# A change to a kernel

A Trainium2 kernel in raw Bass. Each change is traced through the code before it is run; then its result is given, and at the end why.

## The inputs

From the reference program:

~~~python
kernel_name = 'mk_adj_ffn_d1_adj_r2_e8e964'
~~~

The reference program's inputs, by name, type and shape:

~~~text
x: float32 [32, 256, 128]
adj: float32 [32, 256, 256]
nodemask: float32 [32, 256]
L0_gnn_W: float32 [128, 128]
L0_gnn_b: float32 [128]
L0_gnn_a1: float32 [128]
L0_gnn_a2: float32 [128]
L0_gnn_att_b: float32 []
L0_ffn_gate_w: float32 [128, 16]
L0_ffn_gate_b: float32 [16]
L0_ffn_w1: float32 [16, 128, 256]
L0_ffn_b1: float32 [16, 256]
L0_ffn_w2: float32 [16, 256, 128]
L0_ffn_b2: float32 [16, 128]
L0_ffn_gamma: float32 [128]
L0_ffn_beta: float32 [128]
~~~

## The kernel

This version passes the check below. Parts that the changes do not touch are left out, as marked.

~~~python
from contextlib import ExitStack
import concourse.bass as bass
from concourse import mybir
F32 = mybir.dt.float32
BF16 = mybir.dt.bfloat16
I32 = mybir.dt.int32
U32 = mybir.dt.uint32
ALU = mybir.AluOpType
ACT = mybir.ActivationFunctionType
AX = mybir.AxisListType.X
P = 128
D = 128
GRAPHS, NODES = 32, 256
TPG = NODES // P
PAIRS = GRAPHS // 2
RSQRT_BITS = 0x5F3759DF
GUESS_BITS = RSQRT_BITS - (1 << 30) - (1 << 22)
TPP = 2 * TPG
TILES = GRAPHS * TPG
TOKENS = GRAPHS * NODES
XCHUNKS = ((0, 4), (4, 8)) + tuple((lo, lo + 8) for lo in range(8, TILES, 8))
EARLY_X = 3
TPX = max(hi - lo for lo, hi in XCHUNKS)
EXPERTS, HID, TOPK = 16, 256, 2
assert EXPERTS == PAIRS
FC = HID // P
BT = 256
TPB = BT // P
ITEMS = TOKENS * TOPK
FULL = (ITEMS - EXPERTS * (BT - 1)) // BT + 1
TAILS = (ITEMS - FULL * BT) // P + EXPERTS - 1
UNITS = FULL + TAILS
AHEAD = FULL - TAILS
LEAD = 2
ORDER = (tuple(FULL + i for i in range(LEAD)) + tuple(range(AHEAD + LEAD))
         + tuple(b for i in range(LEAD, TAILS) for b in (AHEAD + i, FULL + i)))
assert sorted(ORDER) == list(range(UNITS))
IN_RING = 11
RING = 4
OUT_RING = 8
CAP = TOKENS + P
PAD_ROW = EXPERTS * CAP
RES, TO, WEIGHT = D, 2 * D, 2 * D + 1
RW = 2 * D + 2
HA = D + 2
W2_AT = TPG * HA
GT = 4
GROUPS = TILES // GT
CRING = 4
GOT_RING = 6
STORE_LAG = 3
CBANKS = 4
POOL_X = 5
XROWS = 3
SCATTERS = TPP * TOPK
EPS = 1e-5
def begun(turn, ago=1):
    return not isinstance(turn, int) or turn >= ago
def tiles_of(u):
    return TPB if ORDER[u] < FULL else 1
def sent(u, ring):
    return sum(tiles_of(v) for v in range(u % ring, u + 1, ring))
def valid(pair):
    return not isinstance(pair, int) or 0 <= pair < PAIRS
def build(nc, x, adj, nodemask, gnn_w, gnn_cols, gnn_row, gate_w, gate_b, w1, w2, b1, b2, gamma, beta, out):
    ctx = ExitStack()
    with ctx:
        def sb(name, shape, dt=F32):
            return ctx.enter_context(nc.sbuf_tensor(name, shape, dt))
        def sem(name):
            return ctx.enter_context(nc.semaphore(name))
        sorted_x = nc.dram_tensor("sorted_x", (PAD_ROW + P, RW), F32, kind="Internal").ap()
        b2_even = nc.dram_tensor("b2_even", (EXPERTS, D), F32, kind="Internal").ap()
        token_y = nc.dram_tensor("token_y", (TOKENS * TOPK, D), F32, kind="Internal").ap()
        ident_aug = sb("ident_aug", [P, HA])
        ident = ident_aug[:, 0:P]
        before = sb("before", [P, P], BF16)
# ... lines 78 to 168 left out
        psum = ctx.enter_context(nc.psum_tensor("psum", [P, 8, 512], F32))
        xT_ps, adjT_ps, h_ps, s1_ps, agg_ps, route_ps = (
            psum[:, 0, :], psum[:, 1:3, :], psum[:, 3, :], psum[:, 4, :], psum[:, 5:7, :], psum[:, 7, :])
        agg_v = agg_ps[:, :, 0:TPG * (D + 1)].rearrange("p g (t c) -> p g t c", c=D + 1)
        h_v = h_ps[:, 0:TPG * HA].rearrange("p (t c) -> p t c", c=HA)
        gate_v = route_ps[:, 0:TPP * EXPERTS].rearrange("p (t e) -> p t e", e=EXPERTS)
        rank_v = route_ps[:, TPP * EXPERTS:2 * TPP * EXPERTS].rearrange("p (t e) -> p t e", e=EXPERTS)
        total_v = route_ps[:, 2 * TPP * EXPERTS:(2 * TPP + 1) * EXPERTS]
        sums_v = psum[:, CBANKS + 2, 0:CRING * GT].rearrange("p (q t) -> p q t", t=GT)
        hold_ps = psum[:, CBANKS + 3, :]
        weights_in, consts_in, late_in = sem("weights_in"), sem("consts_in"), sem("late_in")
        w2_in = [sem(f"w2_in{p}") for p in range(2)]
        b2_raw_in, b2_ready, b2_kept = sem("b2_raw_in"), sem("b2_ready"), sem("b2_kept")
        const_done, gate_ready, res_clear = sem("const_done"), sem("gate_ready"), sem("res_clear")
        pool_step, dve_step = sem("pool_step"), sem("dve_step")
        setup_pe, setup_dve = sem("setup_pe"), sem("setup_dve")
        x_in = [sem(f"x_in{c}") for c in range(len(XCHUNKS))]
        adj_in_s = [sem(f"adj_in{p}") for p in range(2)]
        stats1, rstd1_done, rstd1_late, xn_done = sem("stats1"), sem("rstd1_done"), sem("rstd1_late"), sem("xn_done")
        xT_done, xT_copied = sem("xT_done"), sem("xT_copied")
        adjT_g, h_g, s1_done, h_sb_g, sig_g, att_g = (
            sem("adjT_g"), sem("h_g"), sem("s1_done"), sem("h_sb_g"), sem("sig_g"), sem("att_g"))
        agg_g, xmid_done = sem("agg_g"), sem("xmid_done")
        rstd2_done, xn2_done, xrow_done = sem("rstd2_done"), sem("xn2_done"), sem("xrow_done")
        x_kept = sem("x_kept")
        x2T_done, x2T_copied, gate_done = sem("x2T_done"), sem("x2T_copied"), sem("gate_done")
        chosen_done, rank_done, ranks_used, rows_done = (
            sem("chosen_done"), sem("rank_done"), sem("ranks_used"), sem("rows_done"))
        scattered = [sem(f"scattered{p}") for p in range(XROWS)]
        fill_done, table_cols, table_ps, table_done, filled = (
            sem("fill_done"), sem("table_cols"), sem("table_ps"), sem("table_done"), sem("filled"))
        unit_in = [sem(f"unit_in{q}") for q in range(IN_RING)]
        w1_in = [sem(f"w1_in{q}") for q in range(IN_RING)]
        xbT_ps_done, xbT_done, l1_done, hid_done, l2_done, yb_done = (
            sem("xbT_ps_done"), sem("xbT_done"), sem("l1_done"), sem("hid_done"), sem("l2_done"), sem("yb_done"))
        yb_out = [sem(f"yb_out{q}") for q in range(OUT_RING)]
        b1_in, b2_in = sem("b1_in"), sem("b2_in")
        got_in = [sem(f"got_in{q}") for q in range(GOT_RING)]
        summed, square_sums, std_done, z_done, res_done = (
            sem("summed"), sem("square_sums"), sem("std_done"), sem("z_done"), sem("res_done"))
        res_out = [sem(f"res_out{q}") for q in range(CRING)]
        pool_passed, dve_passed, sp_passed = sem("pool_passed"), sem("dve_passed"), sem("sp_passed")
        def free_after(i):
            return 16 * SCATTERS * (i // XROWS)
        x_v = x.rearrange("g (p t) c -> p g (t c)", t=TPG)
        out_v = out.rearrange("g (p t) c -> p g (t c)", t=TPG)
        adj_v = adj.rearrange("g (p t) n -> g p (t n)", t=TPG)
        token_v = token_y.rearrange("(g p t k) c -> p g (t k c)", p=P, t=TPG, k=TOPK)
        block = ctx.enter_context(nc.Block())
        def load_x(engine, c):
            lo, hi = XCHUNKS[c]
            engine.dma_start(xmid[:, lo:hi, :].rearrange("p (g t) c -> p g (t c)", t=TPG), x_v[:, lo // TPG:hi // TPG, :]).then_inc(x_in[c], 16)
        late_from = XCHUNKS[POOL_X][0] // TPP
        def load_w1(engine, u):
            e = engine.value_load(tab[0:1, P + ORDER[u]:P + ORDER[u] + 1], min_val=0, max_val=EXPERTS - 1)
            engine.dma_start(w1_sb[:, u % IN_RING, :], w1[bass.ds(e, 1), :, :].rearrange("a p c -> p (a c)")
                             ).then_inc(w1_in[u % IN_RING], 16)
        @block.sync
        def _(sp):
            for dst, src in ((w_raw[:, :], gnn_w), (vec[:, 0:3], gnn_cols),
                             (h_bias[:, :], gnn_row.rearrange("(a c) -> a c", a=1))):
                sp.dma_start(dst, src).then_inc(weights_in, 16)
            sp.dma_start(mask_rows[:, :], nodemask).then_inc(consts_in, 16)
            def load_adj(i):
                for p in range(2):
                    if begun(i):
                        sp.wait_ge(adjT_g, 2 * i + p - 1)
                    sp.dma_start(adj_in[:, p, :, :].rearrange("p t n -> p (t n)"), adj_v[2 * i + p, :, :]).then_inc(adj_in_s[p], 16)
            def load_w2(e, slot):
                if begun(e, 2):
                    sp.wait_ge(h_g, 2 * e - 2)
                sp.dma_start(w2_raw[:, slot, :], w2[bass.ds(e, 1), :, :].rearrange("a p c -> p (a c)")
                             ).then_inc(w2_in[slot], 16)
            load_adj(0)
            load_w2(0, 0)
            load_x(sp, EARLY_X)
            load_w2(1, 1)
            sp.dma_start(b2_raw, b2).then_inc(b2_raw_in, 16)
            for dst, src in ((gate_w_sb[:, :], gate_w), (gate_last[:, :], gate_w[D - 1, :].partition_broadcast(P)),
                             (gate_b_bc[:, :], gate_b.partition_broadcast(P)),
                             (gamma_bc[:, :], gamma.partition_broadcast(P)),
                             (beta_bc[:, :], beta.partition_broadcast(P))):
                sp.dma_start(dst, src).then_inc(late_in, 16)
            for c in range(EARLY_X + 1, len(XCHUNKS)):
                load_x(sp, c)
            sp.wait_ge(b2_ready, 1)
            sp.dma_start(b2_even, b2_less).then_inc(b2_kept, 16)
            with sp.Fori(1, PAIRS // 2) as j:
                for s in range(2):
                    load_w2(2 * j + s, s)
                    load_adj(2 * j + s - 1)
            load_adj(PAIRS - 1)
            sp.dma_start(b1_sb[:, :, :], b1).then_inc(b1_in, 16)
            sp.wait_ge(b2_kept, 16)
            sp.dma_start(b2_bc[:, :, :], b2_even.partition_broadcast(P)).then_inc(b2_in, 16)
            sp.dma_start(sorted_x[PAD_ROW:PAD_ROW + P, :], pad_rows[:, :]).then_inc(filled, 16)
            sp.wait_ge(fill_done, 1)
            for e in range(0, EXPERTS, 2):
                row = sp.value_load(fill_row[0:1, e:e + 1], min_val=0, max_val=PAD_ROW - P)
                sp.dma_start(sorted_x[bass.ds(row, P), :], pad_rows[:, :]).then_inc(filled, 16)
            sp.wait_ge(table_done, 1)
            def load_unit(u):
                q, n = u % IN_RING, tiles_of(u)
                row = sp.value_load(tab[0:1, ORDER[u]:ORDER[u] + 1], min_val=0, max_val=PAD_ROW + P - n * P)
                if u >= IN_RING:
                    v = u - IN_RING
                    sp.wait_ge(yb_out[v % OUT_RING], 16 * sent(v, OUT_RING))
                    sp.sem_inc(sp_passed, 1)
                sp.dma_start(xb[:, q, 0:n, :], sorted_x[bass.ds(row, n * P), :].rearrange("(p t) c -> p t c", t=n)
                             ).then_inc(unit_in[q], 16)
            sp.wait_ge(filled, 16 * (EXPERTS + 1))
            for slot in range(XROWS):
                sp.wait_ge(scattered[slot], 16 * SCATTERS * len(range(slot, PAIRS, XROWS)))
            sp.sem_inc(sp_passed, 1)
            for u in range(UNITS):
                load_unit(u)
            for u in range(UNITS - OUT_RING, UNITS):
                sp.wait_ge(yb_out[u % OUT_RING], 16 * sent(u, OUT_RING))
            sp.sem_inc(sp_passed, 1)
            def load_group(g):
                q = g % GOT_RING
                if g >= GOT_RING:
                    sp.wait_ge(summed, g - GOT_RING + 1)
                sp.dma_start(got[:, q, :, :, :].rearrange("p (g t) k c -> p g (t k c)", t=TPG),
                             token_v[:, g * GT // TPG:(g + 1) * GT // TPG, :]).then_inc(got_in[q], 16)
            for g in range(GROUPS):
                load_group(g)
            for q in range(CRING):
                sp.wait_ge(res_out[q], 16 * GROUPS // CRING)
        @block.gpsimd
        def _(pool):
            g = nc.gpsimd
            g.memset(ident_aug[:, :], 0.0).then_inc(pool_step, 1)
            g.memset(before[:, :], 1.0).then_inc(pool_step, 1)
            g.memset(pad_rows[:, :], 0.0).then_inc(pool_step, 1)
            g.memset(ones[:, :], 1.0).then_inc(const_done, 1)
            g.memset(ones_f[:, :], 1.0).then_inc(const_done, 1)
            g.memset(neg_half[:, :], -0.5).then_inc(const_done, 1)
            g.memset(eps_t[:, :], EPS).then_inc(const_done, 1)
            g.memset(xnT[:, :], 1.0).then_inc(const_done, 1)
            g.memset(xn2T[:, :], 1.0).then_inc(const_done, 1)
            pool.wait_ge(pool_step, 3)
            g.affine_select(out=ident[:, :], in_=ident[:, :], compare_op=ALU.not_equal, fill=1.0, base=0,
                            pattern=[[-1, P]], channel_multiplier=1).then_inc(const_done, 1)
            g.affine_select(out=before[:, :], in_=before[:, :], compare_op=ALU.is_gt, fill=0.0, base=0,
                            pattern=[[1, P]], channel_multiplier=-1).then_inc(const_done, 1)
            for dst, pattern, base, by_partition in (
                    (iota_e[:, :], [[1, EXPERTS]], 0, 0), (iota_p[:, :], [[0, 1]], 0, 1),
                    (first_row[:, :], [[CAP, EXPERTS]], 0, 0), (result_row[:, :, :].rearrange("p k (g t) -> p k g t", t=TPG),
                     [[1, TOPK], [NODES * TOPK, GRAPHS], [TOPK, TPG]], 0, TPG * TOPK),
                    (unit_of[:, :], [[-FULL, 2]], 0, 1), (pad_rows[:, TO:TO + 1].bitcast(I32), [[0, 1]], ITEMS, 1)):
                g.iota(dst, pattern=pattern, base=base, channel_multiplier=by_partition,
                       allow_small_or_imprecise_dtypes=True).then_inc(const_done, 1)
            def clear_residuals(slot):
                g.memset(xrow[:, slot, 1, :, RES:RES + D], 0.0).then_inc(res_clear, 1)
            def rstd1_of(c):
                lo, hi = XCHUNKS[c]
                pool.wait_ge(stats1, c + 1)
                g.tensor_scalar(rs1[:, lo:hi], mv1[:, lo:hi, 1], EPS, None, ALU.add).then_inc(pool_step, 1)
                g.tensor_scalar(shift1[:, 0, lo:hi], mv1[:, lo:hi, 0], -1.0, None, ALU.mult).then_inc(pool_step, 1)
                pool.wait_ge(pool_step, 3 + 3 * c + 2)
                g.tensor_tensor(rstd1[:, lo:hi], rs1[:, lo:hi], neg_half[:, 0:hi - lo], ALU.pow).then_inc(pool_step, 1)
                pool.wait_ge(pool_step, 3 + 3 * c + 3)
                g.tensor_tensor(shift1[:, 1, lo:hi], shift1[:, 0, lo:hi], rstd1[:, lo:hi], ALU.mult
                                ).then_inc(rstd1_done, (hi - lo) // TPP)
            def scatter(slot):
                for t in range(TPP):
                    for k in range(TOPK):
                        pool.indirect_dma_start(
                            sorted_x, bass.IndirectOffsetOnAxis(ap=rows[:, slot, t, k:k + 1], axis=0),
                            xrow[:, slot, k, t, :], None).then_inc(scattered[slot], 16)
            def turn(i, slot):
                pool.wait_ge(xrow_done, i + 1)
                pool.wait_ge(rows_done, i + 1)
                pool.sem_inc(pool_passed, 1)
                scatter(slot)
            for c in range(POOL_X):
                rstd1_of(c)
                if c < XROWS:
                    clear_residuals(c)
            for i in range(PAIRS):
                turn(i, i % XROWS)
            def send(u):
                q, h = u % IN_RING, u % OUT_RING
                pool.wait_ge(yb_done, u + 1)
                pool.sem_inc(pool_passed, 1)
                for t in range(tiles_of(u)):
                    pool.indirect_dma_start(
                        token_y, bass.IndirectOffsetOnAxis(ap=xb[:, q, t, TO:TO + 1].bitcast(I32), axis=0),
                        yb[:, h, t, :], None, bounds_check=ITEMS - 1, oob_is_err=False).then_inc(yb_out[h], 16)
            for u in range(UNITS):
                send(u)
            def finish(i):
                pool.wait_ge(z_done, i + 1)
                tiles = z[:, i % CRING, :, :]
                g.tensor_tensor(tiles, tiles, xmid[:, i * GT:(i + 1) * GT, :], ALU.add).then_inc(res_done, 1)
# ... lines 365 to 367 left out
        def _(act):
# ... lines 369 to 382 left out
            def transposed2(i):
                act.wait_ge(x2T_done, i + 1)
                if begun(i):
                    act.wait_ge(gate_done, i)
                act.copy(xn2T[0:D - 1, :], xT_ps[0:D - 1, :]).then_inc(x2T_copied, 1)
            def keep(i):
                slot = i % XROWS
                act.wait_ge(res_clear, min(i + 1, XROWS))
                if i >= XROWS:
                    act.wait_ge(scattered[slot], free_after(i))
                act.copy(xrow[:, slot, :, :, TO].bitcast(I32), result_row[:, :, bass.ds(i * TPP, TPP)])
                act.copy(xrow[:, slot, 1, :, 0:D], xn2[:, :, :])
                act.copy(xrow[:, slot, 0, :, 0:2 * D].rearrange("p t (a c) -> p t a c", c=D),
                         xn2[:, :, None, :].broadcast_to([P, TPP, 2, D])).then_inc(x_kept, 1)
            def weigh(i):
                slot = i % XROWS
                act.wait_ge(chosen_done, i + 1)
                for k in range(TOPK):
                    last = act.activation(xrow[:, slot, k, :, WEIGHT], lead[:, :], ACT.Sigmoid, scale=1.0 - 2.0 * k)
                last.then_inc(xrow_done, 1)
            def transposed(i):
                act.wait_ge(xT_done, i + 1)
                if begun(i):
                    act.wait_ge(h_g, 2 * i)
                act.copy(xnT[0:D - 1, :], xT_ps[0:D - 1, :]).then_inc(xT_copied, 1)
            def keep_h(i, p, slot):
                act.wait_ge(h_g, 2 * i + p + 1)
                if begun(i, 2):
                    act.wait_ge(agg_g, 2 * i + p - 3)
                act.copy(h_sb[:, slot, p, :, :], h_v)
                act.copy(w2_sb[:, bass.ds(i, 1), p * D:(p + 1) * D].rearrange("p a c -> p (a c)"), h_ps[:, W2_AT:W2_AT + D]
                         ).then_inc(h_sb_g, 1)
            def sigmoids(i, p, slot):
                if p == 0:
                    act.wait_ge(s1_done, i + 1)
                act.wait_ge(h_sb_g, 2 * i + p + 1)
                if begun(i):
                    act.wait_ge(att_g, 2 * i + p - 1)
                for t in range(TPG):
                    last = act.activation(sig[:, p, t, :], s1_ps[:, p * NODES:(p + 1) * NODES], ACT.Sigmoid,
                                          bias=h_sb[:, slot, p, t, HA - 1:HA])
                last.then_inc(sig_g, 1)
            def norm2(i):
                act.wait_ge(rstd2_done, i + 1)
                if begun(i):
                    act.wait_ge(x2T_done, i)
                    act.wait_ge(x_kept, i)
                for t in range(TPP):
                    last = act.activation(xn2[:, t, :], xmid[:, bass.ds(i * TPP + t, 1), :].rearrange("p a c -> p (a c)"),
                                          ACT.Identity, bias=rs2[:, 1, t:t + 1], scale=rs2[:, 0, t:t + 1])
                last.then_inc(xn2_done, 1)
            def turn(m):
                slot = m % 2
                if valid(m + 1):
                    keep_h(m + 1, 0, 1 - slot)
                if valid(m - 2):
                    transposed2(m - 2)
                if valid(m + 2):
                    norm1(m + 2)
                if valid(m + 1):
                    keep_h(m + 1, 1, 1 - slot)
                    for p in range(2):
                        sigmoids(m + 1, p, 1 - slot)
                if valid(m + 2):
                    transposed(m + 2)
                if valid(m - 2):
                    keep(m - 2)
                    weigh(m - 2)
                if valid(m - 1):
                    norm2(m - 1)
# ... lines 453 to 481 left out
            norm2(1)
            for m in range(3, PAIRS + 2):
                turn(m)
            act.wait_ge(fill_done, 1)
            for e in range(1, EXPERTS, 2):
                row = act.value_load(fill_row[0:1, e:e + 1], min_val=0, max_val=PAD_ROW - P)
                act.dma_start(sorted_x[bass.ds(row, P), :], pad_rows[:, :]).then_inc(filled, 16)
            def relu(u):
                n = tiles_of(u) * P
                e = bass.ds(act.value_load(tab[0:1, P + ORDER[u]:P + ORDER[u] + 1], min_val=0, max_val=EXPERTS - 1), 1)
                act.wait_ge(l1_done, u + 1)
                if u >= RING:
                    act.wait_ge(l2_done, u - RING + 1)
                for c in range(FC):
                    last = act.activation(hid[:, u % RING, c, 0:n], psum[:, 2 + u % 2, c * BT:c * BT + n], ACT.Relu,
                                          bias=b1_sb[:, c, e])
                last.then_inc(hid_done, 1)
# ... lines 499 to 506 left out
            def square(g):
                act.wait_ge(summed, g + 1)
                for t in range(GT):
                    n = g * GT + t
                    if n >= 2:
                        act.wait_ge(square_sums, n - 1)
                    act.activation(squares[:, t % 2, :], psum[:, g % CBANKS, t * D:(t + 1) * D], ACT.Square,
                                   accum_out=sums_v[:, g % CRING, t:t + 1]).then_inc(square_sums, 1)
            def deviation(g):
                q = g % CRING
                act.wait_ge(square_sums, (g + 1) * GT)
                if g >= CRING:
                    act.wait_ge(z_done, g - CRING + 1)
                act.activation(rs3[:, q, 0, :], sums_v[:, q, :], ACT.Sqrt, bias=eps_t[:, :], scale=1.0 / D).then_inc(std_done, 1)
            def store_group(g):
                q = g % CRING
                act.wait_ge(res_done, g + 1)
                act.dma_start(out_v[:, g * GT // TPG:(g + 1) * GT // TPG, :],
                              z[:, q, :, :].rearrange("p (g t) c -> p g (t c)", t=TPG)).then_inc(res_out[q], 16)
# ... lines 526 to 536 left out
        def _(dve):
            v = nc.vector
            steps = [0]
            def step(instruction):
                instruction.then_inc(dve_step, 1)
                steps[0] = steps[0] + 1
                return steps[0]
# ... lines 544 to 555 left out
            def setup_projection():
                dve.wait_ge(setup_pe, 1)
                v.tensor_tensor(h_bias[:, D + 1:D + 2], psum[0:1, 3, 0:1], h_bias[:, D + 1:D + 2], ALU.add
                                ).then_inc(setup_dve, 1)
                dve.wait_ge(setup_pe, 2)
                n = step(v.tensor_copy(mask_t[:, :].rearrange("p (g t) -> p t g", t=TPG),
                                       psum[:, 1, 0:TILES].rearrange("p (t g) -> p t g", t=TPG)))
                v.tensor_copy(u1_bc[:, :], psum[:, 2, 0:P]).then_inc(setup_dve, 1)
                dve.wait_ge(setup_pe, 3)
                v.tensor_copy(w_aug[:, :], psum[:, 0, 0:HA]).then_inc(setup_dve, 1)
                dve.wait_ge(dve_step, n)
                step(v.tensor_tensor(mask_sq[:, :], mask_t[:, :], mask_t[:, :], ALU.mult))
            def setup_b2():
                dve.wait_ge(setup_pe, 4)
                v.tensor_copy(b2_less, psum[0:EXPERTS, 7, 0:D]).then_inc(b2_ready, 1)
            def setup_gate():
                dve.wait_ge(late_in, 16 * 5)
                n = step(v.tensor_tensor(gate_aug[:, 0, :], gate_w_sb[:, :], gate_last[:, :], ALU.subtract))
                dve.wait_ge(dve_step, n)
                v.scalar_tensor_tensor(out=gate_aug[:, 1, :], in0=gate_b_bc[:, :], scalar=ident[:, D - 1:D],
                                       in1=gate_aug[:, 0, :], op0=ALU.mult, op1=ALU.add).then_inc(gate_ready, 1)
            def stats_of(c):
                lo, hi = XCHUNKS[c]
                dve.wait_ge(x_in[c], 16)
                if c:
                    dve.wait_ge(stats1, c)
                for t in range(lo, hi):
                    n = step(v.bn_stats(st1[:, t - lo, :], xmid[:, t, :]))
                dve.wait_ge(dve_step, n)
                for t in range(lo, hi):
                    last = v.bn_aggr(mv1[:, t, :], st1[:, t - lo, :])
                last.then_inc(stats1, 1)
            def attend(i, p, t):
                if t == 0:
                    dve.wait_ge(adjT_g, 2 * i + p + 1)
                    dve.wait_ge(sig_g, 2 * i + p + 1)
                last = v.scalar_tensor_tensor(
                    out=att[:, p, t, :], in0=adjT_ps[:, p, t * NODES:(t + 1) * NODES],
                    scalar=mask_t[:, (2 * i + p) * TPG + t:(2 * i + p) * TPG + t + 1], in1=sig[:, p, t, :], op0=ALU.mult, op1=ALU.mult)
                if t == TPG - 1:
                    last.then_inc(att_g, 1)
            def by_graph(cols, i):
                return cols[:, bass.ds(i * TPP, TPP)].rearrange("p (g t) -> p g t", t=TPG)
            def row_numbers(i):
                dve.wait_ge(rank_done, i + 1)
                return step(v.tensor_tensor(row_of[:, :, :], rank_v, count[:, None, :].broadcast_to([P, TPP, EXPERTS]),
                                            ALU.add))
            def pick(n):
                dve.wait_ge(dve_step, n)
                v.tensor_tensor(count[:, :], count[:, :], total_v, ALU.add).then_inc(ranks_used, 1)
                return step(v.tensor_tensor(picked[:, :, :, :], onehot[:, :, :, :],
                                            row_of[:, :, None, :].broadcast_to([P, TPP, TOPK, EXPERTS]), ALU.mult))
            def place(i, n):
                slot = i % XROWS
                if i >= XROWS:
                    dve.wait_ge(scattered[slot], free_after(i))
                dve.wait_ge(dve_step, n)
                with nc.allow_low_precision(reason="whole numbers below 2**24 are summed in float32, then stored as int32"):
                    v.tensor_reduce(rows[:, slot, :, :], picked[:, :, :, :], axis=AX, op=ALU.add).then_inc(rows_done, 1)
            def residual(i, weave=()):
                weave = list(weave)
                dve.wait_ge(agg_g, 2 * i + 2)
                n = step(v.tensor_tensor(den[:, 0, :, :], agg_v[:, :, :, D], by_graph(mask_t, i), ALU.mult))
                dve.wait_ge(dve_step, n)
                n = step(v.tensor_scalar(den[:, 1, :, :], den[:, 0, :, :], 1e-8, None, ALU.add))
                dve.wait_ge(dve_step, n)
                n = step(v.reciprocal(den[:, 2, :, :], den[:, 1, :, :]))
                if weave:
                    attend(*weave[0])
                dve.wait_ge(dve_step, n)
                n = step(v.tensor_tensor(den[:, 3, :, :], den[:, 2, :, :], by_graph(mask_sq, i), ALU.mult))
                dve.wait_ge(dve_step, n)
                for t in range(TPP):
                    row = xmid[:, i * TPP + t, :]
                    ins = v.scalar_tensor_tensor(out=row, in0=agg_v[:, t // TPG, t % TPG, 0:D],
                                                 scalar=den[:, 3, t // TPG, t % TPG:t % TPG + 1],
                                                 in1=row, op0=ALU.mult, op1=ALU.add)
                ins.then_inc(xmid_done, 1)
                if weave:
                    attend(*weave[1])
            def variance(i, weave=()):
                weave = list(weave)
                dve.wait_ge(xmid_done, i + 1)
                dve.sem_inc(dve_passed, 1)
                for t in range(TPP):
                    n = step(v.bn_stats(st2[:, t, :], xmid[:, i * TPP + t, :]))
                if weave:
                    attend(*weave[0])
                dve.wait_ge(dve_step, n)
                dve.sem_inc(dve_passed, 1)
                for t in range(TPP):
                    n = step(v.bn_aggr(mv2[:, t, :], st2[:, t, :]))
                if weave:
                    attend(*weave[1])
                dve.wait_ge(dve_step, n)
                return step(v.tensor_scalar(var_eps[:, :], mv2[:, :, 1], EPS, -0.5, ALU.add, ALU.mult))
            late = (var_eps1, bits1, [bits1[:, 1, :].bitcast(F32), newton1[:, 2, :], newton1[:, 3, :]], newton1)
            soon = (var_eps, bits, [bits[:, 1, :].bitcast(F32), newton[:, 2, :], newton[:, 3, :], rs2[:, 0, :]], newton)
            def half_bits(n, at=soon):
                dve.wait_ge(dve_step, n)
                return step(v.tensor_scalar(at[1][:, 0, :], at[0][:, :].bitcast(I32), 1, None, ALU.arith_shift_right))
            def first_guess(n, at=soon):
                dve.wait_ge(dve_step, n)
                return step(v.tensor_scalar(at[1][:, 1, :], at[1][:, 0, :], -1.0, float(GUESS_BITS), ALU.mult, ALU.add))
            def square(k, n, at=soon):
                dve.wait_ge(dve_step, n)
                return step(v.tensor_tensor(at[3][:, 0, :], at[2][k], at[2][k], ALU.mult))
            def times_variance(n, at=soon):
                dve.wait_ge(dve_step, n)
                return step(v.tensor_tensor(at[3][:, 1, :], at[3][:, 0, :], at[0][:, :], ALU.mult))
            def better_guess(k, n, at=soon, out=None):
                dve.wait_ge(dve_step, n)
                return step(v.scalar_tensor_tensor(out=at[2][k + 1] if out is None else out, in0=at[3][:, 1, :], scalar=1.5,
                                                   in1=at[2][k], op0=ALU.add, op1=ALU.mult))
            def shift2(n):
                dve.wait_ge(dve_step, n)
                v.scalar_tensor_tensor(out=rs2[:, 1, :], in0=mv2[:, :, 0], scalar=-1.0, in1=rs2[:, 0, :],
                                       op0=ALU.mult, op1=ALU.mult).then_inc(rstd2_done, 1)
            def rstd1_of(c):
                lo, hi = XCHUNKS[c][0], XCHUNKS[c + 1][1]
                dve.wait_ge(stats1, c + 2)
                n = step(v.tensor_scalar(var_eps1[:, :], mv1[:, lo:hi, 1], EPS, -0.5, ALU.add, ALU.mult))
                n = first_guess(half_bits(n, late), late)
                for k in range(2):
                    n = better_guess(k, times_variance(square(k, n, late), late), late)
                n = better_guess(2, times_variance(square(2, n, late), late), late, out=rstd1[:, lo:hi])
                dve.wait_ge(dve_step, n)
                v.scalar_tensor_tensor(out=shift1[:, 1, lo:hi], in0=mv1[:, lo:hi, 0], scalar=-1.0, in1=rstd1[:, lo:hi],
                                       op0=ALU.mult, op1=ALU.mult).then_inc(rstd1_late, (hi - lo) // TPP)
            def largest(i):
                dve.wait_ge(gate_done, i + 1)
                dve.sem_inc(dve_passed, 1)
                for t in range(TPP):
                    n = step(v.max(m8[:, t, :], gate_v[:, t, :]))
                return n
            def which(i, n):
                dve.wait_ge(dve_step, n)
                dve.sem_inc(dve_passed, 1)
                for t in range(TPP):
                    n = step(v.max_index(i8[:, t, :], m8[:, t, :], gate_v[:, t, :]))
                if begun(i):
                    dve.wait_ge(xrow_done, i)
                v.tensor_tensor(lead[:, :], m8[:, :, 0], m8[:, :, 1], ALU.subtract)
                return n
            def one_hot(n):
                dve.wait_ge(dve_step, n)
                return step(v.tensor_tensor(
                    onehot[:, :, :, :],
                    i8[:, :, 0:TOPK].rearrange("p t (k a) -> p t k a", a=1).broadcast_to([P, TPP, TOPK, EXPERTS]),
                    iota_e[:, None, None, :].broadcast_to([P, TPP, TOPK, EXPERTS]), ALU.is_equal))
            def choose(n):
                dve.wait_ge(dve_step, n)
                v.tensor_tensor(chosen[:, :, :], onehot[:, :, 0, :], onehot[:, :, 1, :], ALU.add).then_inc(chosen_done, 1)
            def norm(r):
                r = first_guess(half_bits(r))
                for k in range(3):
                    r = better_guess(k, times_variance(square(k, r)))
                shift2(r)
            def route_and_place(i):
                choose(one_hot(which(i, largest(i))))
                place(i, pick(row_numbers(i)))
            def norm_route_and_place(r, i):
                n = largest(i)
                r = half_bits(r)
                n = which(i, n)
                r = first_guess(r)
                n = one_hot(n)
                r = square(0, r)
                choose(n)
                r = times_variance(r)
                r = better_guess(0, r)
                r = square(1, r)
                r = times_variance(r)
                r = better_guess(1, r)
                n = row_numbers(i)
                r = square(2, r)
                n = pick(n)
                r = times_variance(r)
                r = better_guess(2, r)
                place(i, n)
                shift2(r)
            def graphs(i, p):
                return [(i, p, t) for t in range(TPG)]
            def attend_all(i):
                for p in range(2):
                    for t in range(TPG):
                        attend(i, p, t)
            def turn(m):
                residual(m - 1, graphs(m, 0) if valid(m) else ())
                r = variance(m - 1, graphs(m, 1) if valid(m) else ())
                norm_route_and_place(r, m - 2)
            stats_of(0)
            setup_weights()
            setup_projection()
            stats_of(1)
            stats_of(2)
            setup_b2()
            setup_gate()
            stats_of(3)
            attend_all(0)
            stats_of(4)
            residual(0)
            norm(variance(0))
            attend_all(1)
            stats_of(5)
            residual(1)
            r = variance(1)
            attend_all(2)
            norm_route_and_place(r, 0)
            turn(3)
            stats_of(6)
            rstd1_of(5)
            for m in range(4, PAIRS + 1):
                turn(m)
                if m in (6, 7):
                    stats_of(m + 1)
                if m == 8:
                    rstd1_of(7)
            route_and_place(PAIRS - 1)
            dve.wait_ge(dve_step, steps[0])
            v.tensor_copy(fill_row[:, :], count[:, :]).then_inc(fill_done, 1)
            n = step(v.tensor_tensor(held[:, :], count[:, :], first_row[:, :], ALU.subtract))
            dve.wait_ge(dve_step, n)
            n = step(v.tensor_copy(cnt_i[:, 0, :], held[:, :]))
            dve.wait_ge(dve_step, n)
            n = step(v.tensor_scalar(cnt_i[:, 1, :], cnt_i[:, 0, :], BT.bit_length() - 1, None, ALU.arith_shift_right))
            dve.wait_ge(dve_step, n)
            n = step(v.tensor_copy(nblk[:, 0, :], cnt_i[:, 1, :]))
            dve.wait_ge(dve_step, n)
            n = step(v.tensor_tensor_scan(last_blk[:, 0, :], ones_f[:, 0:EXPERTS], nblk[:, 0, :], 0.0, ALU.mult, ALU.add))
            dve.wait_ge(dve_step, n)
            n = step(v.tensor_scalar(picks[:, 0, 0, :], last_blk[:, 0, :], -1.0, float(FULL), ALU.mult, ALU.add))
            dve.wait_ge(dve_step, n)
            n = step(v.tensor_tensor(picks[:, 0, 1, :], picks[:, 0, 0, :], nblk[:, 0, :], ALU.add))
            dve.wait_ge(dve_step, n)
            n = step(v.tensor_tensor(picks[:, 1, 0, :], picks[:, 0, 1, :], nblk[:, 0, :], ALU.min))
            dve.wait_ge(dve_step, n)
            n = step(v.tensor_scalar(taken[:, :], picks[:, 1, 0, :], 0.0, float(BT), ALU.max, ALU.mult))
            dve.wait_ge(dve_step, n)
            step(v.tensor_copy(start_row[:, 0, :], first_row[:, :]))
            step(v.tensor_tensor(start_row[:, 1, :], first_row[:, :], taken[:, :], ALU.add))
            n = step(v.tensor_tensor(held[:, :], held[:, :], taken[:, :], ALU.subtract))
            dve.wait_ge(dve_step, n)
            n = step(v.tensor_scalar(cnt_i[:, 0, :], held[:, :], float(P - 1), None, ALU.add))
            dve.wait_ge(dve_step, n)
            n = step(v.tensor_scalar(cnt_i[:, 1, :], cnt_i[:, 0, :], P.bit_length() - 1, None, ALU.arith_shift_right))
            dve.wait_ge(dve_step, n)
            n = step(v.tensor_copy(nblk[:, 1, :], cnt_i[:, 1, :]))
            dve.wait_ge(dve_step, n)
            n = step(v.tensor_tensor_scan(last_blk[:, 1, :], ones_f[:, 0:EXPERTS], nblk[:, 1, :], 0.0, ALU.mult, ALU.add))
            dve.wait_ge(dve_step, n)
            n = step(v.tensor_tensor(past[:, :, :], last_blk[:, :, :],
                                     unit_of[:, :, None].broadcast_to([P, 2, EXPERTS]), ALU.is_le))
            dve.wait_ge(dve_step, n)
            step(v.tensor_reduce(blk[:, :, 0], past[:, :, :], axis=AX, op=ALU.add))
            n = step(v.tensor_tensor(picks[:, :, 0, :], past[:, :, :], nblk[:, :, :], ALU.mult))
            dve.wait_ge(dve_step, n)
            n = step(v.tensor_reduce(blk[:, :, 1], picks[:, :, 0, :], axis=AX, op=ALU.add))
            n = step(v.tensor_tensor(picks[:, :, 1, :], iota_e[:, None, :].broadcast_to([P, 2, EXPERTS]),
                                     blk[:, :, 0:1].broadcast_to([P, 2, EXPERTS]), ALU.is_equal))
            dve.wait_ge(dve_step, n)
            n = step(v.tensor_tensor(picks[:, :, 0, :], picks[:, :, 1, :], start_row[:, :, :], ALU.mult))
            dve.wait_ge(dve_step, n)
            step(v.tensor_reduce(blk[:, :, 2], picks[:, :, 0, :], axis=AX, op=ALU.add))
            step(v.tensor_tensor(blk[:, :, 3], unit_of[:, :], blk[:, :, 1], ALU.subtract))
            step(v.tensor_scalar(blk[:, :, 4], blk[:, :, 0], float(EXPERTS), None, ALU.is_lt))
            n = step(v.tensor_scalar(entry[:, :, 1], blk[:, :, 0], float(EXPERTS - 1), None, ALU.min))
            dve.wait_ge(dve_step, n)
            n = step(v.tensor_tensor(blk[:, :, 5], blk[:, :, 3], blk[:, :, 4], ALU.mult))
            dve.wait_ge(dve_step, n)
            n = step(v.scalar_tensor_tensor(out=blk[:, 0, 3:4], in0=blk[:, 0, 5:6], scalar=float(BT), in1=blk[:, 0, 2:3],
                                            op0=ALU.mult, op1=ALU.add))
            n = step(v.scalar_tensor_tensor(out=blk[:, 1, 3:4], in0=blk[:, 1, 5:6], scalar=float(P), in1=blk[:, 1, 2:3],
                                            op0=ALU.mult, op1=ALU.add))
            dve.wait_ge(dve_step, n)
            n = step(v.tensor_scalar(blk[:, :, 1], blk[:, :, 4], -float(PAD_ROW), float(PAD_ROW), ALU.mult, ALU.add))
            dve.wait_ge(dve_step, n)
            step(v.tensor_tensor(entry[:, :, 0], blk[:, :, 3], blk[:, :, 1], ALU.add))
            n = step(v.tensor_scalar(blk[:, 0, 0:1], iota_p[:, :], float(FULL), None, ALU.is_ge))
            dve.wait_ge(dve_step, n)
            n = step(v.tensor_tensor(blk[:, 0, 1:3], entry[:, 1, :], entry[:, 0, :], ALU.subtract))
            dve.wait_ge(dve_step, n)
            v.scalar_tensor_tensor(out=blk[:, 1, 0:2], in0=blk[:, 0, 1:3], scalar=blk[:, 0, 0:1], in1=entry[:, 0, :],
                                   op0=ALU.mult, op1=ALU.add).then_inc(table_cols, 1)
            dve.wait_ge(table_ps, 1)
            v.tensor_copy(tab[:, :], psum[0:1, 0, 0:2 * P]).then_inc(table_done, 1)
            def unit_x(u):
                n = tiles_of(u) * P
                dve.wait_ge(xbT_ps_done, u + 1)
                if u >= RING:
                    dve.wait_ge(l1_done, u - RING + 1)
                v.tensor_copy(xbT[:, u % RING, 0:n], psum[:, u % 2, 0:n]).then_inc(xbT_done, 1)
            def unit_y(u):
                q, h, n = u % IN_RING, u % OUT_RING, tiles_of(u)
                e = bass.ds(dve.value_load(tab[0:1, P + ORDER[u]:P + ORDER[u] + 1], min_val=0, max_val=EXPERTS - 1), 1)
                if u >= OUT_RING:
                    dve.wait_ge(yb_out[h], 16 * sent(u - OUT_RING, OUT_RING))
                dve.wait_ge(l2_done, u + 1)
# ... lines 854 to 862 left out
            def add_beta(k):
                tiles = xmid[:, bass.ds(k * GT, GT), :]
                v.tensor_tensor(tiles, tiles, beta_bc[:, None, :].broadcast_to([P, GT, D]), ALU.add)
# ... lines 866 to 876 left out
            def scale(g):
                q = g % CRING
                dve.wait_ge(std_done, g + 1)
                n = step(v.reciprocal(rs3[:, q, 1, :], rs3[:, q, 0, :]))
                dve.wait_ge(dve_step, n)
                if g >= CRING:
                    dve.wait_ge(res_out[q], 16 * (g // CRING))
                for t in range(GT):
                    last = v.scalar_tensor_tensor(out=z[:, q, t, :], in0=psum[:, g % CBANKS, t * D:(t + 1) * D],
                                                  scalar=rs3[:, q, 1, t:t + 1], in1=gamma_bc[:, :], op0=ALU.mult, op1=ALU.mult)
                last.then_inc(z_done, 1)
# ... lines 888 to 890 left out
        def _(pe):
# ... lines 892 to 904 left out
            pe.wait_ge(setup_dve, 11)
            def centre_b2():
                pe.wait_ge(b2_raw_in, 16)
                mm(psum[0:EXPERTS, 7, 0:D], b2_raw, centre, start=True, stop=True).then_inc(setup_pe, 1)
            def transpose_x(i):
                pe.wait_ge(xn_done, i + 1)
                if i:
                    pe.wait_ge(xT_copied, i)
                if begun(i, 4):
                    pe.wait_ge(x2T_copied, i - 3)
                for t in range(TPP):
                    last = tr(xT_ps[:, t * P:(t + 1) * P], xn[:, t, :], ident[:, :])
                last.then_inc(xT_done, 1)
            def transpose_adj(i):
                for p in range(2):
                    pe.wait_ge(adj_in_s[p], 16 * (i + 1))
                    if begun(i):
                        pe.wait_ge(att_g, 2 * i + p - 1)
                    for jt in range(TPG):
                        for it in range(TPG):
                            last = tr(adjT_ps[:, p, jt * NODES + it * P:jt * NODES + (it + 1) * P],
                                      adj_in[:, p, it, :].rearrange("p (j u) -> p j u", u=TPG)[:, :, jt], ident[:, :])
                    last.then_inc(adjT_g, 1)
            def project(i, p, slot):
                if p == 0:
                    pe.wait_ge(xT_copied, i + 1)
                if begun(i) or p:
                    pe.wait_ge(h_sb_g, 2 * i + p)
                for t in range(TPG):
                    c = (p * TPG + t) * P
                    mm(h_v[:, t, :], xnT[:, c:c + P], w_aug[:, :], start=True, stop=True)
                if p == 0:
                    pe.wait_ge(w2_in[slot], 16 * ((i - slot) // 2 + 1))
                mm(h_ps[:, W2_AT:W2_AT + D], w2_raw[:, slot, p * P:(p + 1) * P], centre, start=True, stop=True).then_inc(h_g, 1)
            def project_s1(i):
                if begun(i):
                    pe.wait_ge(sig_g, 2 * i)
                mm(s1_ps, u1_bc[:, :], xnT[:, :], start=True, stop=True).then_inc(s1_done, 1)
            def aggregate(i, slot):
                if begun(i):
                    pe.wait_ge(xmid_done, i)
                for p in range(2):
                    pe.wait_ge(h_sb_g, 2 * i + p + 1)
                    pe.wait_ge(att_g, 2 * i + p + 1)
                    for it in range(TPG):
                        for jt in range(TPG):
                            last = mm(agg_v[:, p, it, :], att[:, p, jt, it * P:(it + 1) * P], h_sb[:, slot, p, jt, 0:D + 1],
                                      start=(jt == 0), stop=(jt == TPG - 1))
                    last.then_inc(agg_g, 1)
            def transpose_x2(i, fronts):
                pe.wait_ge(xn2_done, i + 1)
                pe.wait_ge(xT_copied, fronts)
                for t in range(TPP):
                    last = tr(xT_ps[:, t * P:(t + 1) * P], xn2[:, t, :], ident[:, :])
                last.then_inc(x2T_done, 1)
            def gate(i):
                if not begun(i):
                    pe.wait_ge(gate_ready, 1)
                pe.wait_ge(x2T_copied, i + 1)
                if begun(i):
                    pe.wait_ge(ranks_used, i)
                for t in range(TPP):
                    last = mm(gate_v[:, t, :], xn2T[:, t * P:(t + 1) * P], gate_aug[:, 1, :], start=True, stop=True)
                last.then_inc(gate_done, 1)
            def rank(i):
                pe.wait_ge(chosen_done, i + 1)
                for t in range(TPP):
                    for s in range(t):
                        mm(rank_v[:, t, :], ones[:, :], chosen[:, s, :], start=(s == 0), stop=False)
                    mm(rank_v[:, t, :], before[:, :], chosen[:, t, :], start=(t == 0), stop=True)
                for t in range(TPP):
                    last = mm(total_v, ones[:, :], chosen[:, t, :], start=(t == 0), stop=(t == TPP - 1))
                last.then_inc(rank_done, 1)
            def turn(m):
                slot = m % 2
                if valid(m + 1):
                    project(m + 1, 0, 1 - slot)
                if valid(m):
                    transpose_adj(m)
                if valid(m - 2):
                    transpose_x2(m - 2, min(m + 2, PAIRS))
                if valid(m + 1):
                    project_s1(m + 1)
                    project(m + 1, 1, 1 - slot)
                if valid(m - 2):
                    gate(m - 2)
                if valid(m + 2):
                    transpose_x(m + 2)
                if valid(m):
                    aggregate(m, slot)
                if valid(m - 2):
                    rank(m - 2)
            transpose_x(0)
            transpose_adj(0)
            project(0, 0, 0)
            project_s1(0)
            project(0, 1, 0)
            transpose_x(1)
            centre_b2()
            aggregate(0, 0)
            project(1, 0, 1)
            project_s1(1)
            project(1, 1, 1)
            transpose_adj(1)
            transpose_x(2)
            project(2, 0, 0)
            project_s1(2)
            aggregate(1, 1)
            transpose_x2(0, 3)
            project(2, 1, 0)
            transpose_adj(2)
            gate(0)
            transpose_x(3)
            project(3, 0, 1)
            project_s1(3)
            project(3, 1, 1)
            aggregate(2, 0)
            rank(0)
            transpose_x(4)
            for m in range(3, PAIRS + 2):
                turn(m)
            pe.wait_ge(table_cols, 1)
            mm(psum[0:1, 0, 0:P], blk[:, 1, 0:1], ident[:, :], start=True, stop=True)
            mm(psum[0:1, 0, P:2 * P], blk[:, 1, 1:2], ident[:, :], start=True, stop=True).then_inc(table_ps, 1)
            pe.wait_ge(table_done, 1)
            def turn_x(u):
                q = u % IN_RING
                pe.wait_ge(unit_in[q], 16 * (u // IN_RING + 1))
                if u >= 2:
                    pe.wait_ge(xbT_done, u - 1)
                for t in range(tiles_of(u)):
                    last = tr(psum[:, u % 2, t * P:(t + 1) * P], xb[:, q, t, 0:D], ident[:, :])
                last.then_inc(xbT_ps_done, 1)
            def layer1(u):
                n = tiles_of(u) * P
                pe.wait_ge(xbT_done, u + 1)
                pe.wait_ge(w1_in[u % IN_RING], 16 * (u // IN_RING + 1))
                if u >= 2:
                    pe.wait_ge(hid_done, u - 1)
                for c in range(FC):
                    last = mm(psum[:, 2 + u % 2, c * BT:c * BT + n],
                              w1_sb[:, u % IN_RING, c * P:(c + 1) * P], xbT[:, u % RING, 0:n],
                              start=True, stop=True)
                last.then_inc(l1_done, 1)
            def layer2(u, e):
                pe.wait_ge(hid_done, u + 1)
                if u >= 2:
                    pe.wait_ge(yb_done, u - 1)
                for t in range(tiles_of(u)):
                    for c in range(FC):
                        last = mm(psum[:, 4 + u % 2, t * D:(t + 1) * D], hid[:, u % RING, c, t * P:(t + 1) * P],
                                  w2_sb[:, e, c * D:(c + 1) * D].rearrange("p a c -> p (a c)"),
                                  start=(c == 0), stop=(c == FC - 1))
                last.then_inc(l2_done, 1)
            def expert_of(u):
                return bass.ds(pe.value_load(tab[0:1, P + ORDER[u]:P + ORDER[u] + 1], min_val=0, max_val=EXPERTS - 1), 1)
            pe.wait_ge(h_sb_g, 2 * PAIRS)
            e2, e1 = expert_of(0), expert_of(1)
            turn_x(0)
            layer1(0)
            turn_x(1)
            layer1(1)
            layer2(0, e2)
            for u in range(2, UNITS + 2):
                e0 = expert_of(u) if u < UNITS else None
                if u < UNITS:
                    turn_x(u)
                if 3 <= u <= UNITS:
                    layer1(u - 1)
                if u >= 3:
                    layer2(u - 2, e2)
                e1, e2 = e0, e1
            def add_pair(g):
                q, bank = g % GOT_RING, g % CBANKS
                pe.wait_ge(got_in[q], 16 * (g // GOT_RING + 1))
                if g >= CBANKS:
                    pe.wait_ge(z_done, g - CBANKS + 1)
                y_v = psum[:, bank, :].rearrange("p (t c) -> p t c", c=D)
                mm(y_v, ident[:, :], got[:, q, :, 0, :], start=True, stop=False)
                mm(y_v, ident[:, :], got[:, q, :, 1, :], start=False, stop=True).then_inc(summed, 1)
            def hold_clock(n):
                for _ in range(n):
                    mm(hold_ps, ident[:, :], w2_sb[:, 0:2, :].rearrange("p e c -> p (e c)"), start=True, stop=True)
            for u in range(UNITS - OUT_RING, UNITS):
                pe.wait_ge(yb_out[u % OUT_RING], 16 * sent(u, OUT_RING))
                hold_clock(tiles_of(u))
            hold_clock(2)
            for g in range(GROUPS):
                add_pair(g)
def kernel(x, adj, nodemask, L0_gnn_W, L0_gnn_b, L0_gnn_a1, L0_gnn_a2, L0_gnn_att_b, L0_ffn_gate_w, L0_ffn_gate_b,
           L0_ffn_w1, L0_ffn_b1, L0_ffn_w2, L0_ffn_b2, L0_ffn_gamma, L0_ffn_beta):
    import numpy as np
    import concourse.bacc as bacc
    from concourse.bass_utils import run_bass_kernel_spmd
    w1, w2 = np.asarray(L0_ffn_w1), np.asarray(L0_ffn_w2)
    w2 = w2.transpose(0, 2, 1)
    b1 = np.asarray(L0_ffn_b1).reshape(EXPERTS, FC, P).transpose(2, 1, 0)
    a1, a2, b = np.asarray(L0_gnn_a1), np.asarray(L0_gnn_a2), np.asarray(L0_gnn_b)
    att_b = np.asarray(L0_gnn_att_b).reshape(1)
    arrays = dict(
        x=x, adj=adj, nodemask=nodemask, gnn_w=L0_gnn_W, gnn_cols=np.stack([a1, a2, b], axis=1),
        gnn_row=np.concatenate([b, att_b, att_b]), gate_w=L0_ffn_gate_w, gate_b=L0_ffn_gate_b, w1=w1, w2=w2,
        b1=b1, b2=np.asarray(L0_ffn_b2).T,
# ... lines 1108 to 1110 left out
    args = [nc.dram_tensor(name, a.shape, F32, kind="ExternalInput").ap() for name, a in arrays.items()]
    out = nc.dram_tensor("out_dram", (GRAPHS, NODES, D), F32, kind="ExternalOutput").ap()
# ... lines 1113 to 1115 left out
~~~

## The check

Each version is built for the chip and then run in the instruction-level simulator with its race detector on. The run must end, and the outputs must be finite and agree with the reference within bounds. A version can fail by a data race, a semaphore race, a deadlock, NaN or inf, wrong values, a read of memory that it has not written, or a refusal by the build. The simulator fills memory that was never written with NaN and refuses most reads of bytes that still belong to an earlier tile.

## Change 1, to the kernel above

~~~diff
--- before.py
+++ after.py
@@ -251,9 +251,12 @@
                 sp.dma_start(dst, src).then_inc(late_in, 16)
             for c in range(EARLY_X + 1, len(XCHUNKS)):
                 load_x(sp, c)
+            for e in range(2, 4):
+                load_w2(e, e % 2)
+                load_adj(e - 1)
             sp.wait_ge(b2_ready, 1)
             sp.dma_start(b2_even, b2_less).then_inc(b2_kept, 16)
-            with sp.Fori(1, PAIRS // 2) as j:
+            with sp.Fori(2, PAIRS // 2) as j:
                 for s in range(2):
                     load_w2(2 * j + s, s)
                     load_adj(2 * j + s - 1)
@@ -749,23 +752,26 @@
             setup_projection()
             stats_of(1)
             stats_of(2)
+            stats_of(3)
+            attend_all(0)
+            residual(0)
+            norm(variance(0))
             setup_b2()
             setup_gate()
-            stats_of(3)
-            attend_all(0)
+            attend_all(1)
             stats_of(4)
-            residual(0)
-            norm(variance(0))
-            attend_all(1)
-            stats_of(5)
+            choose(one_hot(which(0, largest(0))))
             residual(1)
+            place(0, pick(row_numbers(0)))
             r = variance(1)
             attend_all(2)
-            norm_route_and_place(r, 0)
+            norm(r)
             turn(3)
+            stats_of(5)
+            turn(4)
             stats_of(6)
             rstd1_of(5)
-            for m in range(4, PAIRS + 1):
+            for m in range(5, PAIRS + 1):
                 turn(m)
                 if m in (6, 7):
                     stats_of(m + 1)
@@ -1000,26 +1006,26 @@
             project_s1(0)
             project(0, 1, 0)
             transpose_x(1)
-            centre_b2()
-            aggregate(0, 0)
             project(1, 0, 1)
             project_s1(1)
             project(1, 1, 1)
+            transpose_x(2)
+            aggregate(0, 0)
             transpose_adj(1)
-            transpose_x(2)
+            centre_b2()
             project(2, 0, 0)
             project_s1(2)
+            transpose_x2(0, 3)
+            gate(0)
+            project(2, 1, 0)
             aggregate(1, 1)
-            transpose_x2(0, 3)
-            project(2, 1, 0)
+            rank(0)
             transpose_adj(2)
-            gate(0)
             transpose_x(3)
             project(3, 0, 1)
             project_s1(3)
             project(3, 1, 1)
             aggregate(2, 0)
-            rank(0)
             transpose_x(4)
             for m in range(3, PAIRS + 2):
                 turn(m)
~~~

### Trace

1. Hunks in order.
 - SP: `load_w2`/`load_adj` for e=2,3 are peeled ahead of `wait_ge(b2_ready, 1)`, and `Fori` starts at 2 (w2_raw, adj_in, h_g, adjT_g, b2_ready).
 - DVE prologue: stats_of(3), attend_all(0), residual(0) and norm(variance(0)) move ahead of setup_b2/setup_gate. Pair 0's routing is split around residual(1). norm(r) replaces the woven form. stats_of(5), stats_of(6) and rstd1_of(5) move later, and turn(4) is peeled.
 - PE prologue: project(1,·) and transpose_x(2) come before aggregate(0). centre_b2 follows transpose_adj(1). transpose_x2(0) and gate(0) precede project(2,1). rank(0) follows aggregate(1). Banks 0, 1-2, 3, 4, 5-6 and 7 are touched.

2. SP coverage. The peel issues w2 2, adj 1, w2 3, adj 2. The Fori, j=2..7, issues w2 4..15 and adj 3..14; adj 15 follows. Nothing is lost or doubled. `load_w2(2,0)` waits h_g 2, and `load_w2(3,1)` waits h_g 4, which is project(1,1), the last reader of slot 1. `load_adj(2)` waits adjT_g 3 and 4. All of these precede centre_b2 on PE, so SP reaches b2_ready.

3. DVE statistics. The order is still 0..8: 5 after turn(3), 6 after turn(4), 7 and 8 at m=6,7. `rstd1_of(5)` waits stats1 ≥ 7, already met. Chunks 5-6 are pairs 8-11; norm1(8) is in ACT turn(6), while DVE turn(4) needs only sigmoids(4), from ACT turn(3). No circle. Raw xmid rows of pair 4 (tiles 16-19, chunk 3) are read long before residual(4).

4. Bank 7: can gate(0) overwrite b2 before setup_b2 reads it? rstd2_done 1 now comes before setup_b2, so that chain no longer protects it. gate(0) does execute `pe.wait_ge(gate_ready, 1)`, raised by the scalar_tensor_tensor issued after setup_b2's copy on DVE's FIFO and after a wait on the first gate_aug step. That keeps the banks apart. rank(0) waits chosen_done 1, after which() read gate_v. gate(1) waits ranks_used 1, after row_numbers and the total_v add.

5. Bank 0. transpose_x(2) waits xT_copied 2. transpose_x2(0,3) waits xT_copied 3, so transposed(2) has drained the bank. transpose_x(3) has no x2T wait (`begun(3, 4)` is false), but gate(0) waited x2T_copied 1 earlier on PE. transpose_x(4) waits x2T_copied 1 itself.

6. att is single-buffered per p. Could attend(1) overwrite what aggregate(0) reads? attend(1,p) needs adjT_g 3+p, and transpose_adj(1) follows aggregate(0); matmuls complete in program order, as the Trainium skill states for TensorE. For pair 2, transpose_adj(2) follows aggregate(1). h_sb slot 0 is rewritten by keep_h(2,p) only after agg_g 1+p. aggregate(1) waits xmid_done 1, so banks 5-6 are drained. xnT: transposed(2) waits h_g 4, after project_s1(1); transposed(3) waits h_g 6, after project_s1(2).

7. rs2 and routing state. norm(r) for pair 1 no longer contains largest(0), which had ordered it after norm2(0). The earlier largest(0) waits gate_done 1, and gate(0) follows transpose_x2(0), which waited xn2_done 1; norm2(0) has finished. Turn(3)'s largest(1) does the same for pair 1. onehot has no writer between choose and pick(0). `place` still waits pick's dve_step number, and the numbers follow trace order.

8. Deadlock, printed engines. residual(0) needs aggregate(0): att_g 2 from attend_all(0), earlier on DVE. setup_b2 needs centre_b2, after transpose_adj(1), which needs att_g 1-2 and adj 1. largest(0) needs gate(0), which needs gate_ready and norm2(0), both served. aggregate(1) needs attend_all(1), before largest(0). rank(0) needs chosen_done, raised before residual(1); row_numbers(0) comes after. project_s1(2) needs sig_g 4, and those sigmoids need attend(0) only. The graph is acyclic.

9. ACT's prologue is left out. Two placements matter: norm1(2) must precede norm2(0), and transposed2(0) must precede keep_h(2,1), because gate(0) now stands before project(2,1). The old PE order already forces norm2(0) before keep_h(2,1) and transposed2(0) before transposed(3). The printed ACT turn puts transposed2 between the two keep_h calls. The hidden order cannot be settled here.

10. Weighing: every moved access on the printed lines keeps an ordering wait. The riskiest is gate(0) over bank 7, closed by `pe.wait_ge(gate_ready, 1)`. The remaining doubt is a deadlock through ACT's unseen prologue. The forecast is a pass.

Verdict before the run: it passes the check (chance of passing: 73 in 100).

### Result

The version passed the check. It also gave the right result on a Trainium2 chip.

## Why change 1 passed

A near version failed with a data race:

~~~text
PsumBankConflict: PSUM bank conflict (core 0): PE WRITE(psum) and the earlier DVE READ(psum) both use PSUM bank 7, partitions 0-31, and nothing orders them: the earlier instruction is DVE instruction #98 and engine PE is only synchronized with DVE instructions through #97.
Prior Instruction I-7592 : DVE TensorCopy wait:S[setup_pe]>=4 out=[dt.float32@hid_set+1024:[[2048, 16], [1, 128]]] in=[dt.float32@psum_set+3584:[[4096, 16], [1, 128]]]  update:S[b2_ready]++1
[cut]
~~~

From that version to this one:

~~~diff
--- before.py
+++ after.py
@@ -755,8 +755,8 @@
             stats_of(3)
             attend_all(0)
-            setup_gate()
             residual(0)
             norm(variance(0))
             setup_b2()
+            setup_gate()
             attend_all(1)
             stats_of(4)
~~~

The easiest place to break is PSUM bank 7. `centre_b2()` puts its product there, setup_b2's `v.tensor_copy(b2_less, psum[0:EXPERTS, 7, 0:D])` reads it, and gate(0) then writes `gate_v` in the same bank. Change 1 moves `norm(variance(0))` ahead of setup_b2, so the chain rstd2_done, norm2, transpose_x2, x2T_copied reaches gate(0) without covering the copy.

What keeps it right is `pe.wait_ge(gate_ready, 1)` in gate(0), because setup_gate() still stands after setup_b2(). The increment is on an instruction behind the copy on DVE's strict FIFO, after a wait on another such instruction.

The near version had setup_gate() before residual(0), so gate_ready was raised before the copy. Its message names DVE #98, the TensorCopy that waits setup_pe>=4 and updates b2_ready, with PE synchronized only through #97. In that order #97 is likely shift2's rstd2_done instruction, directly before the copy; the PE write is likely gate(0)'s matmul, which the message does not name.

The rule that two engines may not use one bank and quadrant without order stands in the message and in the Trainium skill on PSUM, which reports wrong data and an error on chip for such pairs. The near version's chip behaviour is not run.

The trace in hindsight. The forecast was right. Step 4 decided it: it saw that the rstd2_done chain no longer covers the copy and named the gate_ready wait; the near version kept that line but raised gate_ready before the copy, so the wait no longer covered it.

Step 3 is false in "DVE turn(4) needs only sigmoids(4)": its `largest(2)` waits gate_done 3, hence transposed2(2) in ACT turn(4); residual(3) also waits agg_g 8. The conclusion stands, since norm1(8) is in ACT turn(6).

Step 8 is false in "those sigmoids need attend(0) only": sigmoids(1, p) also wait s1_done 2 (at p = 0) and h_sb_g 3+p, which earlier PE and ACT work supplies.

Step 9 rested on ACT's left-out prologue and left the deadlock open; the run settles that its order fits. Its count of two placements is too low: project(1, 0) and project(1, 1) now stand before aggregate(0) and wait xT_copied 2 and h_sb_g 3, so transposed(1) and keep_h(1, 0) must precede norm2(0) on ACT as well.

To carry over. When prologue blocks are reordered around a shared PSUM bank, find which semaphore the next writer waits on and check that its increment is on the last reader of the bank, on a later compute instruction of that reader's engine, or behind a wait or an explicit drain that covers that reader, since a chain that covered that reader before may now be raised ahead of it.
